# A change to a kernel

A Trainium2 kernel in raw Bass. Each change is traced through the code before it is run; then its result is given, and at the end why.

## The inputs

The reference program's inputs, by name, type and shape:

~~~text
x: float32 [8, 100, 256]
ctx_1024: float32 [8, 361, 256]
L0_attn_Win_f: float32 [1024, 256]
L0_attn_convw_f: float32 [512, 4]
L0_attn_convb_f: float32 [512]
L0_attn_Wx_f: float32 [80, 512]
L0_attn_Wdt_f: float32 [512, 16]
L0_attn_bdt_f: float32 [512]
L0_attn_Alog_f: float32 [512, 32]
L0_attn_Dp_f: float32 [512]
L0_attn_Wout_f: float32 [256, 512]
L0_attn_ln_g_f: float32 [256]
L0_attn_ln_b_f: float32 [256]
L0_attn_Win_b: float32 [1024, 256]
L0_attn_convw_b: float32 [512, 4]
L0_attn_convb_b: float32 [512]
L0_attn_Wx_b: float32 [80, 512]
L0_attn_Wdt_b: float32 [512, 16]
L0_attn_bdt_b: float32 [512]
L0_attn_Alog_b: float32 [512, 32]
L0_attn_Dp_b: float32 [512]
L0_attn_Wout_b: float32 [256, 512]
L0_attn_ln_g_b: float32 [256]
L0_attn_ln_b_b: float32 [256]
L0_attn_Wfuse: float32 [256, 512]
L0_attn_bfuse: float32 [256]
L0_xattn_Wv: float32 [256, 256]
L0_xattn_Wk: float32 [256, 256]
L0_xattn_Wq: float32 [256, 256]
L0_xattn_Wo: float32 [256, 256]
L0_xattn_bo: float32 [256]
L0_ffn_Wg: float32 [256, 8]
L0_ffn_W1: float32 [8, 256, 1024]
L0_ffn_b1: float32 [8, 1024]
L0_ffn_W2: float32 [8, 1024, 256]
L0_ffn_b2: float32 [8, 256]
L0_ffn_Ws1: float32 [256, 1024]
L0_ffn_bs1: float32 [1024]
L0_ffn_Ws2: float32 [1024, 256]
L0_ffn_bs2: float32 [256]
~~~

## The kernel

This version passes the check below. Parts that the changes do not touch are left out, as marked.

~~~python
from contextlib import ExitStack
import numpy as np
import concourse.bass as bass
from concourse import mybir
F32 = mybir.dt.float32
F32R = mybir.dt.float32r
BF16 = mybir.dt.bfloat16
I32 = mybir.dt.int32
U32 = mybir.dt.uint32
ALU = mybir.AluOpType
ACT = mybir.ActivationFunctionType
AX = mybir.AxisListType
P = 128
B, L, D = 8, 100, 256
T = B * L
KD = D // P
DI = 2 * D
CT = DI // P
N = 32
R = D // 16
TAPS = 4
S = 361
KT = -(-S // P)
SE = S + S % 2
SL = S - (KT - 1) * P
H = 16
HD = D // H
HT = H // KD
F = 1024
FT = F // P
E = 8
# ... lines 32 to 35 left out
Q = 2
BQ = B // Q
TQ = T // Q
DIRS = 2
PADS = 4
# ... lines 41 to 50 left out
SCALED_SLOTS, SB_DECAYS = 2, 2
# ... lines 52 to 55 left out
GROUPS = H // 2
# ... lines 57 to 71 left out
SHARED_LAG, HIDDEN_SLOTS, FETCHED_EARLY = 2, 4, 2
ROUTE_CONSTS = 16
KEY_BANK, HEAD_BANK = 7, 6
# ... lines 75 to 85 stand in the diff
SILU_EARLY = 2
MIX_EARLY = ((0, 0), (0, 1), (0, 2), (0, 3), (1, 0), (1, 1))
# ... lines 88 to 92 left out
V_TAP, V_CONVB, V_BDT, V_D, V_ALOG = 0, TAPS, TAPS + 1, TAPS + 2, TAPS + 3
# ... lines 94 to 109 left out
def products_of(d):
    early = [("z", c) for c in range(CT) if d == 0 and c < SILU_EARLY]
# ... lines 112 to 117 left out
def bank_jobs():
    jobs = []
# ... lines 120 to 142 left out
    turns(0, 1)
    jobs.append((("fuse", 0), "v"))
# ... lines 145 to 155 stand in the diff
    return jobs
JOBS = bank_jobs()
JOB = {key: n for n, (key, _) in enumerate(JOBS)}
# ... lines 159 to 161 left out
def decoder_layer(nc, x, ctxT, winT, wxT, wdtT, woutT, vec, ln_g, ln_b, wfuseT, bfuse,
                  wqT, wkT, wvT, woT, bo, wg, w1, b1, w2, b2, out):
    stack = ExitStack()
    with stack:
        def sb(name, shape, dt=F32, scope=stack):
            return scope.enter_context(nc.sbuf_tensor(name, shape, dt))
        def sem(name):
# ... lines 169 to 176 stand in the diff
        xn_tok = sb("xn_tok", [L, B, D])
        stats = sb("stats", [L, DIRS * B, 6])
# ... lines 179 to 201 left out
        early = ExitStack()
# ... lines 203 to 223 left out
        rows_dram = [nc.dram_tensor(f"rows{d}", [2, N, T], F32, kind="Internal").ap() for d in range(DIRS)]
        mixer.close()
        late = ExitStack()
        mix_pair = [[(dt_sb, dtu)[h // 2][d][0:L, 2 * (h % 2):2 * (h % 2) + 2, 0:D] for h in range(B // 2)]
                    for d in range(DIRS)]
# ... lines 229 to 236 stand in the diff
        wq_sb, wk_sb, wv_sb, wo_sb = (sb(n, [P, KD, D], scope=attn) for n in ("wq_sb", "wk_sb", "wv_sb", "wo_sb"))
        wk_part, wv_part = ([sb(f"{w}_{n}", [P, KD, D], F32R, scope=attn) for n in "hl"] for w in ("wk", "wv"))
        v_sb = [sb(f"v{r}", [P, KT, H // PAR, VW], scope=attn) for r in range(2)]
        probs = [sb(f"probs{r}", [L, 2, KT * P], scope=attn) for r in range(2)]
# ... lines 241 to 248 left out
        def in_place(name, shape):
            with ExitStack() as first:
                raw = sb(f"{name}_raw", shape, scope=first)
# ... lines 252 to 259 left out
        before = sb("before", [L, L], BF16, scope=moe)
# ... lines 261 to 272 left out
        xn3_part = [sb(f"xn3_{n}", [P, KD, T], F32R, scope=moe) for n in "hl"]
# ... lines 274 to 316 left out
        mixw_in = sem("mixw_in")
        bias_in = sem("bias_in")
# ... lines 319 to 324 stand in the diff
        route_consts = sem("route_consts")
        blanks_stored = sem("blanks_stored")
# ... lines 327 to 363 left out
        job_done = sem("job_done")
        copied = {"a": sem("copied_by_act"), "v": sem("copied_by_dve")}
# ... lines 366 to 399 left out
        y_summed = sem("y_summed")
        last_product = sem("last_product")
# ... lines 402 to 409 stand in the diff
        k_high = sem("k_high")
        kv_split = sem("kv_split")
        ctx_split = sem("ctx_split")
        k_done = sem("k_done")
        v_done = sem("v_done")
        k_copied = sem("k_copied")
        v_copied = sem("v_copied")
        scores_ready = sem("scores_ready")
# ... lines 418 to 437 left out
        def bank(key):
            shift = FIRST_BANK + (len(MIX_EARLY) if JOB[key] > LAST_OF_MIXER else 0)
            return ps[:, (JOB[key] + shift) % 8, :]
        def job_bank_free(eng, key):
            before = JOB[key] - 8
            if before >= 0:
                eng.wait_ge(copied[OWNER[before]], COPIED[before])
        def job_result(eng, key):
            eng.wait_ge(job_done, JOB[key] + 1)
        def job_copied(eng, key):
            eng.wait_ge(copied[OWNER[JOB[key]]], COPIED[JOB[key]])
        def chunk(q):
            return slice(q * TQ, (q + 1) * TQ)
        def pair(h):
            return slice(2 * h, 2 * h + 2)
        def tile(k):
            return slice(k * P, (k + 1) * P)
        def head_at(pos):
# ... lines 456 to 461 stand in the diff
            return probsT[g // 2 % 2][g % 2 * 2 + i]
        def turned_probs_free(eng, b, g):
            step = STEPS_OF * b + g // 2
            if step >= 2:
                eng.wait_ge(pv_done, step - 1)
# ... lines 467 to 478 left out
        def _(sp):
# ... lines 480 to 499 left out
            def load_row(to, signal, which, i):
                d, q, _, n = place(i)
                sp.dma_start(to[:], rows_dram[d][which, n:n + 1, chunk(q)].rearrange("o t -> (o t)")
                             .partition_broadcast(P)).then_inc(signal, 16)
# ... lines 504 to 511 left out
            for i in range(STEPS):
# ... lines 513 to 516 left out
                if on_pool(ahead) and ahead < STEPS:
                    if ahead // POOL_EVERY >= B_SLOTS:
# ... lines 519 to 528 stand in the diff
                             w1[at].rearrange("e (k p) f -> p (e k) f", p=P)).then_inc(signal, 16)
                sp.dma_start(to[:, B1_AT:WP], b1[at].rearrange("e p f -> p (e f)")).then_inc(signal, 16)
# ... lines 531 to 536 stand in the diff
            sp.dma_start(b1_shared[:], b1[E]).then_inc(shared_in, 16)
            sp.dma_start(shared_raw[:, W2_AT:B1_AT].rearrange("p (f d) -> p f d", f=FT),
# ... lines 539 to 554 stand in the diff
                if turn > 0:
                    sp.wait_ge(tile_silu, FT * turn)
# ... lines 557 to 575 left out
            sp.dma_start(out.rearrange("b l d -> (b l) d"), sums[FIRST_ROW:FIRST_ROW + T]).then_inc(out_stored, 16)
            sp.wait_ge(out_stored, 16)
        @block.gpsimd
        def _(pool):
            made = 0
            def fill(t, value):
                nonlocal made
                nc.gpsimd.memset(t, value).then_inc(consts, 1)
                made += 1
                pool.wait_ge(consts, made)
            def where(t, compare, value, base, pattern, step):
                nonlocal made
                nc.gpsimd.affine_select(out=t, in_=t, compare_op=compare, fill=value, base=base, pattern=pattern,
                                        channel_multiplier=step).then_inc(consts, 1)
                made += 1
# ... lines 591 to 599 stand in the diff
            fill(row_sel[:], 0.0)
            for part in range(3):
                where(row_sel[:], ALU.not_equal, 1.0, -part * N, [[-1, N]], 1)
# ... lines 603 to 607 left out
            def pool_inflow(i):
                d, q, cp, _ = place(i)
# ... lines 610 to 617 left out
            def state_times_c(i):
# ... lines 619 to 621 left out
                nc.gpsimd.tensor_tensor(st, st, c_row[i % C_SLOTS][:].unsqueeze(1).broadcast_to([P, CP, TQ]),
                                        ALU.mult).then_inc(product_ready, 1)
            pool.wait_ge(dtu_ready, DIRS * CT)
            for i in range(STEPS - 1):
                if on_pool(i + POOL_AHEAD) and i + POOL_AHEAD < STEPS:
                    pool_inflow(i + POOL_AHEAD)
# ... lines 628 to 658 stand in the diff
                ins.then_inc(route_consts, 1)
# ... lines 660 to 673 left out
            constant(nc.gpsimd.affine_select(out=up_to[:], in_=up_to[:], compare_op=ALU.is_ge, fill=0.0, base=0,
                                             pattern=[[1, E], [-1, E]], channel_multiplier=0))
            constant(nc.gpsimd.iota(level[:], [[P, LEVELS]], base=0, channel_multiplier=0,
# ... lines 677 to 682 stand in the diff
            constant(nc.gpsimd.tensor_tensor(shared_out, shared_out, share[:].broadcast_to([P, FT * D]), ALU.mult))
# ... lines 684 to 697 stand in the diff
                nc.gpsimd.tensor_tensor(low[:], hidden_raw[u % HIDDEN_SLOTS][:], high[:].bitcast(F32), ALU.subtract
# ... lines 699 to 735 left out
        def _(act):
# ... lines 737 to 740 left out
            def copy_out(key, dst, src, func=ACT.Copy, **how):
                job_result(act, key)
                nc.scalar.activation(dst, src, func, **how).then_inc(copied["a"], 1)
# ... lines 744 to 888 left out
            def copy_mixed(d, k, q):
                j, key = d * KD + k, ("mixT", d, k, q)
                turn = reverse if d else seqs
                copy_out(key, seqs(xT[:, j, chunk(q)]), turn(bank(key)[:, 0:TQ]), ACT.Identity,
                         scale=lng_sb[:, j:j + 1], bias=lnb_sb[:, j:j + 1])
# ... lines 894 to 896 left out
            root(Q + MIX_NORMS, B + BQ)
# ... lines 898 to 920 stand in the diff
                    nc.scalar.activation(probs[g % 2][:, j, 0:S], ps[0:L, g % 2 * 2 + j, 0:S], ACT.Exp,
                                         bias=neg_max[:, r, h:h + 1], accum_out=mass[:, r, h:h + 1]
                                         ).then_inc(probs_ready, 1)
            def copy_probs(b, g):
                act.wait_ge(probsT_ready, GROUPS * b + (g + 1))
# ... lines 926 to 928 left out
            def attend_step(b, s):
                for g in (2 * s, 2 * s + 1):
                    if (b, g) == (B - 1, ROOT_AT):
                        root(2 * Q + MIX_NORMS + 1, 0, B - 1)
# ... lines 933 to 947 stand in the diff
            for k in range(KD):
                job_result(act, ("xn3T", k, 0))
# ... lines 950 to 956 left out
            for u in range(UNITS):
                q, ft = divmod(u, FT)
                raw = hidden_raw[u % HIDDEN_SLOTS]
# ... lines 960 to 965 left out
                nc.scalar.activation(hidden_part[u % HIDDEN_SLOTS][0][:], raw[:], ACT.Copy).then_inc(hidden_high, 1)
# ... lines 967 to 1010 left out
        def _(pe):
# ... lines 1012 to 1031 left out
            def three(to, w, x, first, last):
                for n, (i, j) in enumerate(((0, 0), (0, 1), (1, 0))):
                    mm = nc.tensor.matmul(to, w[i], x[j], start=(first and n == 0), stop=(last and n == 2))
                return mm
# ... lines 1036 to 1178 left out
            def turn_mixed(d, q):
                pe.wait_ge(xn_ready, B + (B if d == 0 else B + (q + 1) * BQ))
# ... lines 1181 to 1189 left out
            turn_mixed(0, 1)
            fuse(0)
# ... lines 1192 to 1198 stand in the diff
                    turned(("xn2T", k, q), lambda b: xn_tok[:, b, tile(k)])
            def queries(q):
                for k in range(KD):
# ... lines 1202 to 1262 stand in the diff
                        m, j, par = head_at(pos)
                        mm = nc.tensor.matmul(ps[j * QUAD:(j + 1) * QUAD, HEAD_BANK, m * L:(m + 1) * L],
                                              v_sb[r][0:size, kt, m * QUADS + j, par * HD:par * HD + QUAD],
                                              turned_probs(b, pos // 2, pos % 2)[0:size, kt * L:(kt + 1) * L],
                                              start=(par == 0 and kt == 0), stop=(par == PAR - 1 and kt == KT - 1))
# ... lines 1268 to 1280 stand in the diff
                                          stop=(m == KD - 1))
                mm.then_inc(wo_done, 1)
            def attend_step(b, s):
                for g in (2 * s, 2 * s + 1):
# ... lines 1285 to 1289 left out
                        weigh_values(before, before % 2, (s - 1) % STEPS_OF)
                    if b > 0 and g == MASS_AT:
# ... lines 1292 to 1318 stand in the diff
                for s in range(STEPS_OF):
                    attend_step(b, s)
            weigh_values(B - 1, (B - 1) % 2, STEPS_OF - 1)
            spread_mass(B - 1)
            def turn_x3(q):
                pe.wait_ge(xn_ready, (1 + DIRS + 1) * B + (q + 1) * BQ)
# ... lines 1325 to 1463 left out
        def _(dve):
# ... lines 1465 to 1483 left out
            def norm_root(at, size):
                nonlocal norms
                norms += 1
                cols = slice(at, at + size)
                dve.wait_ge(std_ready, norms)
                step(nc.vector.reciprocal(rstd[:, cols], std[:, cols]))
            def norm_apply(at, src, dst):
                nc.vector.tensor_scalar(dst, src, moments[:, at, 0:1], rstd[:, at:at + 1],
                                        ALU.subtract, ALU.mult).then_inc(xn_ready, 1)
# ... lines 1493 to 1508 left out
            def copy_out(key, dst, src):
                job_result(dve, key)
                nc.vector.tensor_copy(dst, src).then_inc(copied["v"], 1)
# ... lines 1512 to 1516 left out
            for q in range(Q):
                for k in range(KD):
                    job_copied(dve, ("xnT", k, q))
                    nc.vector.tensor_copy(seqs(xT[:, KD + k, chunk(q)]), reverse(xT[:, k, chunk(q)])
# ... lines 1521 to 1528 stand in the diff
                                                  ALU.mult)
                ins.then_inc(diag_ready, 1)
# ... lines 1531 to 1534 left out
            for d in range(DIRS):
                for c in range(CT):
# ... lines 1537 to 1540 left out
                    padded, to = u_pad[g % PADS], seqs(u_sb[d][:, c, :])
                    for k in range(TAPS - 1):
                        tap = vec_sb[d][:, c, V_TAP + k:V_TAP + k + 1]
                        ins = nc.vector.scalar_tensor_tensor(to, padded[:, :, k:k + L], tap, to, ALU.mult, ALU.add)
                        if k < TAPS - 2:
                            step(ins)
                    ins.then_inc(conv_ready, 1)
# ... lines 1548 to 1551 left out
            def step_size(d, c):
# ... lines 1553 to 1557 left out
                nc.vector.tensor_tensor(e, e, v, ALU.subtract).then_inc(soft_ready, 1)
                dve.wait_ge(soft_ready, g)
                nc.vector.tensor_tensor(l, l, e, ALU.add).then_inc(dt_ready, 1)
                dve.wait_ge(dt_ready, g)
                dve.wait_ge(u_ready, g)
                nc.vector.tensor_tensor(e, l, u_sb[d][:, c, :], ALU.mult).then_inc(dtu_ready, 1)
# ... lines 1564 to 1658 left out
            def copy_mixed(d, q):
# ... lines 1660 to 1662 left out
                nc.vector.tensor_scalar(seqs(xT[:, j, chunk(q)]), turn(bank(key)[:, 0:TQ]), lng_sb[:, j:j + 1],
                                        lnb_sb[:, j:j + 1], ALU.mult, ALU.add).then_inc(copied["v"], 1)
# ... lines 1665 to 1672 left out
            def add_fused(h):
                job_result(dve, ("fuse", h))
                x_pair = x_tok[:, pair(h), :].rearrange("l b d -> l (b d)")
                nc.vector.tensor_tensor(x_pair, x_pair, bank(("fuse", h))[0:L, :], ALU.add
                                        ).then_inc(copied["v"], 1)
            dve.wait_ge(bias_added, 1)
            for q in range(Q):
# ... lines 1680 to 1683 left out
                job_copied(dve, ("fuse", h))
# ... lines 1685 to 1710 stand in the diff
                                        AX.X, ALU.max, negate=True).then_inc(max_ready, 1)
            def copy_probs(b, g):
                dve.wait_ge(probsT_ready, GROUPS * b + (g + 1))
                turned_probs_free(dve, b, g)
                nc.vector.tensor_copy(turned_probs(b, g, 0)[:], ps[:, 4, 0:KT * L]).then_inc(probsT_copied[0], 1)
            def invert_mass(b):
                dve.wait_ge(probs_ready, 2 * GROUPS * (b + 1))
# ... lines 1718 to 1736 left out
            def add_attention(b):
# ... lines 1738 to 1740 left out
                nc.vector.tensor_tensor(x2, x2, ps[0:L, KEY_BANK, 0:D], ALU.add).then_inc(x2_ready, 1)
            def attend_step(b, s):
                nonlocal steps
                for g in (2 * s, 2 * s + 1):
# ... lines 1745 to 1764 left out
                    if (b, g) == (B - 1, ROOT_AT):
                        norm_root(0, B - 1)
                        for j in range(BQ):
# ... lines 1768 to 1788 stand in the diff
            for j in range(BQ, B - 1):
                norm_apply(j, x_tok[:, j, :], rows_src[:, j, 0:D])
            copy_heads(B - 1)
            normalise_heads(B - 1)
            for k in range(KD):
                dve.wait_ge(xn3_high, k + 1)
                nc.vector.tensor_tensor(xn3_part[1][:, k, chunk(0)], bank(("xn3T", k, 0))[:, 0:TQ],
                                        xn3_part[0][:, k, chunk(0)].bitcast(F32), ALU.subtract).then_inc(xn3_low[0], 1)
# ... lines 1797 to 1949 left out
        rows = np.concatenate([c.reshape(DI, -1) for c in columns], axis=1)
# ... lines 1951 to 1992 left out
~~~

## The check

Each version is built for the chip and then run in the instruction-level simulator with its race detector on. The run must end, and the outputs must be finite and agree with the reference within bounds. A version can fail by a data race, a semaphore race, a deadlock, NaN or inf, wrong values, a read of memory that it has not written, or a refusal by the build. The simulator fills memory that was never written with NaN and refuses most reads of bytes that still belong to an earlier tile.

## Change 1, to the kernel above

~~~diff
--- before.py
+++ after.py
@@ -75,11 +75,15 @@
 QUAD = 32
 PAR = QUAD // HD
 VW = 3 * HD
-HEAD_CONSTS = 5
-MASS_AT, PROJECT_AT, KEYS_AT, VALUES_AT = 1, 2, (3, 4), (5, 6)
+HEAD_CONSTS = 2
+MASS_AT, PROJECT_AT, VALUES_AT = 1, 2, (3, 4)
 QUADS = P // QUAD
-FIRST_KEYS, FIRST_VALUES = (0, 1), (4, 5)
-CONSTS = 10 + E
+BLOCK = P // 2
+STACKED = 3 * HD
+STACKS = H // 2
+KEYS_HIGH, KEYS_LOW, QUERIES_HIGH, QUERIES_LOW = (0, 1), 2, (0, 2), 1
+FIRST_BATCHES = 2
+CONSTS = 7 + E
 TURNS = 2
 MIXW, MOEW = 16 * 9, 16 * 2
 FIRST_BANK = 4
@@ -145,11 +149,20 @@
     turns(1, 1)
     for h in range(1, B // 2):
         jobs.append((("fuse", h), "v"))
+    for m in range(KD):
+        jobs.append((("kT", 0, m), "v"))
     for q in range(Q):
         for k in range(KD):
-            jobs.append((("xn2T", k, q), "v" if q else "a"))
+            jobs.append((("xn2T", k, q), "a"))
+        if q == 0:
+            jobs.append((("v", 0, 1), "a"))
+        else:
+            for m in range(KD):
+                jobs.append((("kT", 1, m), "v"))
         for m in range(KD):
             jobs.append((("qT", m, q), "v"))
+        for b, part in (((0, 0),), ((1, 1), (1, 0)))[q]:
+            jobs.append((("v", b, part), "v" if b else "a"))
     for q in range(Q):
         for k in range(KD):
             jobs.append((("xn3T", k, q), "v" if q else "a"))
@@ -169,8 +182,6 @@
             return stack.enter_context(nc.semaphore(name))
         ps = stack.enter_context(nc.psum_tensor("ps", [P, 8, BANK], F32))
         ident = sb("ident", [P, P])
-        head_mask = sb("head_mask", [P, HT])
-        par_mask = sb("par_mask", [P, PAR])
         one = sb("one", [P, 1])
         prefer = sb("prefer", [L, E])
         x_tok = sb("x_tok", [L, B, D])
@@ -229,8 +240,12 @@
         mix_tok = [[mix_pair[d][b // 2][:, b % 2, :] for b in range(B)] for d in range(DIRS)]
         attn = ExitStack()
         xn2T = sb("xn2T", [P, KD, T], scope=attn)
-        q_part = [[sb(f"q_{n}{i}", [P, KD, T], F32R, scope=attn) for n in "hl"] for i in range(PAR)]
-        kT_part = [[sb(f"kT_{n}{r}", [P, KD, SE], F32R, scope=attn) for n in "hl"] for r in range(2)]
+        q_part = [sb(f"q_{n}", [P, KD, T], F32R, scope=attn) for n in "hl"]
+        kT_part = [sb(f"kT_{n}", [P, KD, SE], F32R, scope=attn) for n in "hl"]
+        q_stack = sb("q_stack", [P, STACKS, T], F32R, scope=attn)
+        k_stack = [sb(f"k_stack{r}", [P, STACKS, SE], F32R, scope=attn) for r in range(2)]
+        q_rows = nc.dram_tensor("q_rows", [H, STACKED, T], F32, kind="Internal").ap()
+        k_rows = [nc.dram_tensor(f"k_rows{r}", [H, STACKED, SE], F32, kind="Internal").ap() for r in range(2)]
         probsT = [[sb(f"probsT{r}{j}", [P, KT * L], scope=attn) for j in range(QUADS)] for r in range(2)]
         ctx_sb = [sb(f"ctx{r}", [P, KD, S], scope=attn) for r in range(2)]
         ctx_part = [[sb(f"ctx_{n}{r}", [P, KD, SE], F32R, scope=attn) for n in "hl"] for r in range(2)]
@@ -319,6 +334,7 @@
         xT_reversed = sem("xT_reversed")
         gate_ready = sem("gate_ready")
         attnw_in = sem("attnw_in")
+        wo_in = sem("wo_in")
         ctx_in = [sem(f"ctx_in{r}") for r in range(2)]
         moew_in = sem("moew_in")
         shared_in = sem("shared_in")
@@ -402,8 +418,10 @@
         mix_done = sem("mix_done")
         mix_copied = sem("mix_copied")
         y_gated = sem("y_gated")
-        probs_zeroed = sem("probs_zeroed")
-        mask_ready = sem("mask_ready")
+        q_stored = sem("q_stored")
+        k_stored = [sem(f"k_stored_{n}") for n in ("high", "low")]
+        q_stacked = [sem(f"q_stacked{q}") for q in range(Q)]
+        k_stacked = [sem(f"k_stacked{r}") for r in range(2)]
         v_zeroed = sem("v_zeroed")
         inv_rows_ready = sem("inv_rows_ready")
         q_high = sem("q_high")
@@ -456,6 +474,38 @@
             m, rest = divmod(pos, HT)
             par, j = divmod(rest, P // QUAD)
             return m, j, par
+        def block_rows(i):
+            return slice(i * BLOCK, i * BLOCK + STACKED)
+        def keys_at(b, g):
+            if g == GROUPS - 1 and b + 2 < B:
+                return b + 2, 0
+            if g == 0 and 1 <= b < B - 1:
+                return b + 1, 1
+            return None
+        def values_at(b, g):
+            return (b + 1, VALUES_AT.index(g)) if g in VALUES_AT and 1 <= b < B - 1 else None
+        def keys_done(eng, b, m):
+            if b < FIRST_BATCHES:
+                job_result(eng, ("kT", b, m))
+            else:
+                eng.wait_ge(k_done, KD * (b - FIRST_BATCHES) + m + 1)
+        def keys_copied(eng, b, m):
+            if b < FIRST_BATCHES:
+                job_copied(eng, ("kT", b, m))
+            else:
+                eng.wait_ge(k_copied, KD * (b - FIRST_BATCHES) + m + 1)
+        def values_done(eng, b):
+            if b < FIRST_BATCHES:
+                job_result(eng, ("v", b, 0))
+            else:
+                eng.wait_ge(v_done, 2 * (b - FIRST_BATCHES) + 2)
+        def values_copied(eng, b):
+            if b < FIRST_BATCHES:
+                job_copied(eng, ("v", b, 0))
+            else:
+                eng.wait_ge(v_copied, 2 * (b - FIRST_BATCHES) + 2)
+        def key_tile(kt):
+            return slice(kt * P, min((kt + 1) * P, S))
         def group(b, g):
             return (b, b % 2, g) if g < GROUPS else (b + 1, (b + 1) % 2, g - GROUPS)
         def turned_probs(b, g, i):
@@ -519,10 +569,15 @@
                         sp.wait_ge(pool_inflow_ready, ahead // POOL_EVERY - B_SLOTS + 1)
                     load_b_row(ahead)
             job_result(sp, ("mix", DIRS - 1, B // 2 - 1))
-            for w_dram, w_sbuf in ((wqT, wq_sb), (wkT, wk_sb), (wvT, wv_sb), (woT, wo_sb)):
+            for w_dram, w_sbuf in ((wkT, wk_sb), (wvT, wv_sb), (wqT, wq_sb)):
                 sp.dma_start(w_sbuf[:], w_dram.rearrange("(k p) e -> p k e", p=P)).then_inc(attnw_in, 16)
             for b in range(2):
                 sp.dma_start(ctx_sb[b][:], ctxT[b].rearrange("(k p) s -> p k s", p=P)).then_inc(ctx_in[b], 16)
+            by_head = woT.rearrange("(m a j e) d -> a j e m d", a=PAR, j=QUADS, e=HD)
+            for j in range(QUADS):
+                for par in range(PAR):
+                    at = (j * PAR + par) * HD
+                    sp.dma_start(wo_sb[at:at + HD], by_head[par, j]).then_inc(wo_in, 16)
             def load_first(to, e, signal):
                 at = bass.ds(e, 1)
                 sp.dma_start(to[:, W1_AT:W2_AT].rearrange("p (k f) -> p k f", k=KD),
@@ -531,6 +586,35 @@
             def load_second(to, e, signal):
                 sp.dma_start(to[:, W2_AT:B1_AT].rearrange("p (f d) -> p f d", f=FT),
                              w2[bass.ds(e, 1)].rearrange("e (f p) d -> p (e f) d", p=P)).then_inc(signal, 16)
+            def store_part(rows, parts, at, signal):
+                for m in range(KD):
+                    heads = rows[m * HT:(m + 1) * HT, at * HD:(at + 1) * HD, :]
+                    sp.dma_start(heads, parts[:, m, :].bitcast(F32)).then_inc(signal, 16)
+            def store_keys(b):
+                r = b % 2
+                if b >= 2:
+                    sp.wait_ge(k_stacked[r], 16 * 2 * (b // 2))
+                sp.wait_ge(k_high, KD * (b + 1))
+                for at in KEYS_HIGH:
+                    store_part(k_rows[r], kT_part[0], at, k_stored[0])
+                keys_copied(sp, b, KD - 1)
+                store_part(k_rows[r], kT_part[1], KEYS_LOW, k_stored[1])
+            def store_queries(q):
+                rows, high, low = (t[:, :, chunk(q)] for t in (q_rows, *q_part))
+                sp.wait_ge(q_high, KD * (q + 1))
+                for at in QUERIES_HIGH:
+                    store_part(rows, high, at, q_stored)
+                job_copied(sp, ("qT", KD - 1, q))
+                store_part(rows, low, QUERIES_LOW, q_stored)
+            def load_context(b):
+                sp.wait_ge(ctx_split, 2 * (b - 1))
+                sp.dma_start(ctx_sb[b % 2][:], ctxT[b].rearrange("(k p) s -> p k s", p=P)).then_inc(ctx_in[b % 2], 16)
+            load_context(2)
+            store_keys(0)
+            store_queries(0)
+            store_keys(1)
+            load_context(3)
+            store_queries(1)
             job_copied(sp, ("fuse", B // 2 - 1))
             sp.dma_start(shared_raw[:, W1_AT:W2_AT].rearrange("p (k f) -> p k f", k=KD),
                          w1[E].rearrange("(k p) f -> p k f", p=P)).then_inc(shared_in, 16)
@@ -539,16 +623,15 @@
                          w2[E].rearrange("(f p) d -> p f d", p=P)).then_inc(shared_in, 16)
             sp.dma_start(wg_sb[:], wg.rearrange("(k p) e -> p k e", p=P)).then_inc(moew_in, 16)
             sp.dma_start(b2_sb[:], b2).then_inc(moew_in, 16)
+            for b in range(FIRST_BATCHES, B):
+                store_keys(b)
+                if b + 2 < B:
+                    load_context(b + 2)
             sp.wait_ge(route_consts, ROUTE_CONSTS)
             for rows in (slice(0, FIRST_ROW), slice(FIRST_ROW + T, ROWS)):
                 blanks = blank_rows[0:rows.stop - rows.start]
                 sp.dma_start(token_rows[rows], blanks).then_inc(blanks_stored, 16)
                 sp.dma_start(sums[rows], blanks[:, 0:D]).then_inc(blanks_stored, 16)
-            with sp.Fori(1, B // 2) as i:
-                for r in range(2):
-                    sp.wait_ge(ctx_split, 4 * i + (2 * r - 2))
-                    sp.dma_start(ctx_sb[r][:], ctxT[bass.ds(2 * i + r, 1)].rearrange("b (k p) s -> p (b k) s", p=P)
-                                 ).then_inc(ctx_in[r], 16)
             def load_weights(k):
                 r, turn = k % W_SLOTS, k - W_SLOTS + 1
                 e = sp.value_load(expert_of[0:1, k:k + 1], min_val=0, max_val=E - 1)
@@ -591,9 +674,6 @@
                 pool.wait_ge(consts, made)
             fill(ident[:], 0.0)
             where(ident[:], ALU.not_equal, 1.0, 0, [[-1, P]], 1)
-            fill(head_mask[:], HD ** -0.5)
-            where(head_mask[:], ALU.is_ge, 0.0, 0, [[-HD, HT]], 1)
-            where(head_mask[:], ALU.is_ge, 0.0, HD - 1, [[HD, HT]], -1)
             fill(one[:], 1.0)
             for e in range(E):
                 fill(prefer[:, e:e + 1], float(E - e))
@@ -628,31 +708,55 @@
                 state_times_c(i)
             def split_into(part, raw, done, count):
                 high, low = part
-                ones_of = one[:].unsqueeze(2) if len(raw.shape) == 3 else one[:]
+                ones_of = one[:]
+                for _ in raw.shape[2:]:
+                    ones_of = ones_of.unsqueeze(2)
                 nc.gpsimd.tensor_tensor(high, raw, ones_of.broadcast_to(raw.shape), ALU.mult).then_inc(done, 1)
                 pool.wait_ge(done, count + 1)
                 nc.gpsimd.tensor_tensor(low, raw, high.bitcast(F32), ALU.subtract).then_inc(done, 1)
-            def split_context(b, r, loads):
-                pool.wait_ge(ctx_in[r], 16 * loads)
-                if not isinstance(b, int) or b >= 2:
-                    pool.wait_ge(v_done, 2 * b - 2)
+            def split_context(b):
+                r = b % 2
+                pool.wait_ge(ctx_in[r], 16 * (b // 2 + 1))
+                if b >= 2:
+                    values_done(pool, b - 2)
                 split_into([part[:, :, 0:S] for part in ctx_part[r]], ctx_sb[r][:], ctx_split, 2 * b)
+            def load_stack(to, rows, signal):
+                for i in range(2):
+                    nc.gpsimd.dma_start(to[block_rows(i)], rows[i::2].rearrange("t r s -> r t s")).then_inc(signal, 16)
+            def stack_keys(b):
+                r = b % 2
+                if b >= 2:
+                    pool.wait_ge(scores_ready, GROUPS * (b - 1))
+                pool.wait_ge(k_stored[0], 16 * 4 * (b + 1))
+                pool.wait_ge(k_stored[1], 16 * 2 * (b + 1))
+                load_stack(k_stack[r], k_rows[r], k_stacked[r])
+            def stack_queries(q):
+                pool.wait_ge(q_stored, 16 * 6 * (q + 1))
+                load_stack(q_stack[:, :, chunk(q)], q_rows[:, :, chunk(q)], q_stacked[q])
             job_result(pool, ("mix", DIRS - 1, B // 2 - 1))
             for r in range(2):
                 nc.gpsimd.memset(v_sb[r][:], 0.0).then_inc(v_zeroed, 1)
-            pool.wait_ge(attnw_in, 16 * 4)
-            for n, (part, raw) in enumerate(((wk_part, wk_sb), (wv_part, wv_sb))):
-                split_into([t[:] for t in part], raw[:], kv_split, 2 * n)
+            pool.wait_ge(attnw_in, 16 * 3)
+            split_into([t[:] for t in wk_part], wk_sb[:], kv_split, 0)
+            heads_of = dict(a=PAR, j=QUADS, e=HD)
+            raw = wv_sb[:].rearrange("p k d -> p (k d)").rearrange("p (x a j e) -> p a x j e", **heads_of)
+            parts = [t[:].rearrange("p k d -> p (k d)").rearrange("p (x j a e) -> p a x j e", **heads_of)
+                     for t in wv_part]
+            for par in range(PAR):
+                split_into([t[:, par] for t in parts], raw[:, par], kv_split, 2 * (par + 1))
             for r in range(2):
                 for part in ctx_part[r]:
                     nc.gpsimd.memset(part[:, :, S:].bitcast(F32), 0.0).then_inc(kv_split, 1)
             for b in range(2):
-                split_context(b, b, 1)
-            for r in range(2):
-                nc.gpsimd.memset(probs[r][:, :, S:], 0.0).then_inc(probs_zeroed, 1)
+                split_context(b)
+            stack_keys(0)
+            stack_queries(0)
             pool.wait_ge(xn_ready, (1 + DIRS + 1) * B)
             nc.gpsimd.tensor_tensor(x_tok[:], x_tok[:], bias_tok[:, 1:2, :].broadcast_to([L, B, D]), ALU.add
                                     ).then_inc(bias_added, 1)
+            stack_keys(1)
+            split_context(2)
+            stack_queries(1)
             set_up = 0
             def constant(ins):
                 nonlocal set_up
@@ -677,6 +781,8 @@
                                     allow_small_or_imprecise_dtypes=True))
             constant(nc.gpsimd.iota(tile_no[:], [[1, TILES]], base=0, channel_multiplier=0,
                                     allow_small_or_imprecise_dtypes=True))
+            split_context(3)
+            stack_keys(2)
             pool.wait_ge(shared_in, W1_LOADED + 16)
             shared_out = shared_raw[:, W2_AT:B1_AT]
             constant(nc.gpsimd.memset(share[:], SHARED))
@@ -684,14 +790,10 @@
             assert set_up == ROUTE_CONSTS
             for n, cols in enumerate((slice(W1_AT, W2_AT), slice(W2_AT, B1_AT))):
                 split_into([part[:, cols] for part in shared_part], shared_raw[:, cols], shared_split, 2 * n)
-            split_context(2, 0, 2)
-            def prepare(b, r, next_loads):
-                split_context(b + 1, 1 - r, next_loads)
-            job_copied(pool, ("qT", KD - 1, Q - 1))
-            with pool.Fori(1, B // 2 - 1) as i:
-                prepare(2 * i, 0, i + 1)
-                prepare(2 * i + 1, 1, i + 2)
-            prepare(B - 2, 0, B // 2)
+            for b in range(3, B):
+                if b > 3:
+                    split_context(b)
+                stack_keys(b)
             def low_hidden(u):
                 high, low = hidden_part[u % HIDDEN_SLOTS]
                 pool.wait_ge(hidden_high, u + 1)
@@ -898,23 +1000,42 @@
             copy_mixed(1, 0, 1)
             def high_queries(m, q):
                 job_result(act, ("qT", m, q))
-                for i in range(PAR):
-                    ins = nc.scalar.activation(q_part[i][0][:, m, chunk(q)], bank(("qT", m, q))[:, 0:TQ],
-                                               ACT.Identity, scale=par_mask[:, i:i + 1])
-                ins.then_inc(q_high, 1)
-            act.wait_ge(mask_ready, 1)
+                nc.scalar.activation(q_part[0][:, m, chunk(q)], bank(("qT", m, q))[:, 0:TQ], ACT.Copy,
+                                     scale=HD ** -0.5).then_inc(q_high, 1)
+            def high_keys(b, m):
+                keys_done(act, b, m)
+                if b:
+                    act.wait_ge(k_stored[0], 16 * 4 * b)
+                src = bank(("kT", b, m))[:, 0:SE] if b < FIRST_BATCHES else ps[:, KEY_BANK, 0:SE]
+                nc.scalar.activation(kT_part[0][:, m, :], src, ACT.Copy).then_inc(k_high, 1)
+            def first_values(part):
+                size, tiles = ((P, (0, 1)), (SL, (2,)))[part]
+                job_result(act, ("v", 0, part))
+                for n, kt in enumerate(tiles):
+                    to = v_sb[0][0:size, kt].rearrange("p h (c e) -> p h c e", e=HD)[:, :, 0:VW // HD:2, :]
+                    ins = nc.scalar.activation(to, bank(("v", 0, part))[0:size, n * D:(n + 1) * D].rearrange(
+                        "p (h c e) -> p h c e", c=PAR, e=HD), ACT.Copy)
+                ins.then_inc(copied["a"], 1)
             root(Q + MIX_NORMS + 1, 0)
+            for m in range(KD):
+                high_keys(0, m)
             for k in range(KD):
                 copy_out(("xn2T", k, 0), xn2T[:, k, chunk(0)], bank(("xn2T", k, 0))[:, 0:TQ])
             root(Q + MIX_NORMS + 2, BQ)
+            act.wait_ge(v_zeroed, 2)
+            first_values(1)
             for m in range(KD):
                 high_queries(m, 0)
-            def high_keys(b, r, m, at=KEY_BANK):
-                act.wait_ge(k_done, 2 * b + (m + 1))
-                nc.scalar.activation(kT_part[r][0][:, m, :], ps[:, at, 0:SE], ACT.Copy).then_inc(k_high, 1)
+            first_values(0)
+            for k in range(KD):
+                copy_out(("xn2T", k, 1), xn2T[:, k, chunk(1)], bank(("xn2T", k, 1))[:, 0:TQ])
+            for m in range(KD):
+                high_keys(1, m)
+            for m in range(KD):
+                high_queries(m, 1)
             def exponentials(b, r, g):
                 act.wait_ge(max_ready, GROUPS * b + (g + 1))
-                if not isinstance(b, int) or GROUPS * b + g >= 2:
+                if GROUPS * b + g >= 2:
                     act.wait_ge(probsT_ready, GROUPS * b + (g - 1))
                 for j in range(2):
                     h = 2 * g + j
@@ -933,15 +1054,10 @@
                     copy_probs(b, g)
                     if group(b, g + 2)[0] < B:
                         exponentials(*group(b, g + 2))
-                    if g in KEYS_AT and b + 1 < B:
-                        high_keys(b + 1, (b + 1) % 2, KEYS_AT.index(g))
-            for m in range(KD):
-                high_keys(0, 0, m, FIRST_KEYS[m])
-            act.wait_ge(probs_zeroed, 2)
+                    if keys_at(b, g):
+                        high_keys(*keys_at(b, g))
             exponentials(0, 0, 0)
             exponentials(0, 0, 1)
-            for m in range(KD):
-                high_queries(m, 1)
             for b in range(B):
                 for s in range(STEPS_OF):
                     attend_step(b, s)
@@ -1192,7 +1308,7 @@
             turn_mixed(1, 1)
             for h in range(1, B // 2):
                 fuse(h)
-            pe.wait_ge(attnw_in, 16 * 4)
+            pe.wait_ge(attnw_in, 16 * 3)
             def turn_x2(q):
                 pe.wait_ge(xn_ready, (1 + DIRS) * B + (q + 1) * BQ)
                 for k in range(KD):
@@ -1202,61 +1318,73 @@
                     job_copied(pe, ("xn2T", k, q))
                 for m in range(KD):
                     product(("qT", m, q), P, TQ, [(wq_sb[:, k, tile(m)], xn2T[:, k, chunk(q)]) for k in range(KD)])
-            def keys(b, r, m, at=KEY_BANK):
+            def keys(b, m):
                 if m == 0:
                     pe.wait_ge(ctx_split, 2 * b + 2)
-                    if not isinstance(b, int) or b > 1:
+                if b < FIRST_BATCHES:
+                    key = ("kT", b, m)
+                    job_bank_free(pe, key)
+                    to, done = bank(key)[:, 0:SE], job_done
+                else:
+                    to, done = ps[:, KEY_BANK, 0:SE], k_done
+                    if m == 0:
+                        values_copied(pe, b - 1)
+                    else:
+                        keys_copied(pe, b, m - 1)
+                for k in range(KD):
+                    mm = three(to, [part[:, k, tile(m)] for part in wk_part],
+                               [part[:, k, :] for part in ctx_part[b % 2]], k == 0, k == KD - 1)
+                mm.then_inc(done, 1)
+            def values(b, part):
+                if b < FIRST_BATCHES:
+                    key = ("v", b, part)
+                    job_bank_free(pe, key)
+                    to, done = bank(key), job_done
+                else:
+                    to, done = ps[:, KEY_BANK, :], v_done
+                    if part == 0:
                         pe.wait_ge(x2_ready, b - 1)
-                elif at == KEY_BANK:
-                    pe.wait_ge(k_copied, 2 * b + m)
-                for k in range(KD):
-                    mm = three(ps[:, at, 0:SE], [part[:, k, tile(m)] for part in wk_part],
-                               [part[:, k, :] for part in ctx_part[r]], k == 0, k == KD - 1)
-                mm.then_inc(k_done, 1)
-            def values(b, r, part, at=KEY_BANK):
-                if at == KEY_BANK:
-                    if part == 0:
-                        pe.wait_ge(k_copied, 2 * b + KD)
                     else:
-                        pe.wait_ge(v_copied, 2 * b + part)
+                        pe.wait_ge(v_copied, 2 * (b - FIRST_BATCHES) + part)
                 for kt in ((0, 1), (2,))[part]:
                     size = P if kt < KT - 1 else SL
                     for k in range(KD):
-                        mm = three(ps[0:size, at, kt % 2 * D:(kt % 2 + 1) * D],
-                                   [part[:, k, kt * P:kt * P + size] for part in ctx_part[r]],
+                        mm = three(to[0:size, kt % 2 * D:(kt % 2 + 1) * D],
+                                   [part[:, k, kt * P:kt * P + size] for part in ctx_part[b % 2]],
                                    [part[:, k, :] for part in wv_part], k == 0, k == KD - 1)
-                mm.then_inc(v_done, 1)
+                mm.then_inc(done, 1)
             def scores(b, r, g):
-                m = 2 * g // HT
-                if g % (GROUPS // KD) == 0:
-                    pe.wait_ge(k_copied, 2 * b + (m + 1))
-                if not isinstance(b, int) or GROUPS * b + g >= 2:
+                if g == 0:
+                    pe.wait_ge(k_stacked[r], 16 * 2 * (b // 2 + 1))
+                    if b % BQ == 0:
+                        pe.wait_ge(q_stacked[b // BQ], 16 * 2)
+                if GROUPS * b + g >= 2:
                     pe.wait_ge(probs_ready, 2 * GROUPS * b + (2 * g - 2))
-                for n, (hi, lo) in enumerate(((0, 0), (0, 1), (1, 0))):
-                    for i in range(2):
-                        _, j, par = head_at(2 * g + i)
-                        rows = slice(j * QUAD, (j + 1) * QUAD)
-                        mm = nc.tensor.matmul(ps[0:L, g % 2 * 2 + i, 0:SE],
-                                              q_part[par][hi][rows, m, b * L:(b + 1) * L],
-                                              kT_part[r][lo][rows, m, :], start=(n == 0), stop=(n == 2))
+                for i in range(2):
+                    mm = nc.tensor.matmul(ps[0:L, g % 2 * 2 + i, 0:SE],
+                                          q_stack[block_rows(i), g, b * L:(b + 1) * L],
+                                          k_stack[r][block_rows(i), g, :], start=True, stop=True)
                 mm.then_inc(scores_ready, 1)
             def turn_probs(b, g):
                 pe.wait_ge(probs_ready, 2 * GROUPS * b + (2 * g + 2))
-                if not isinstance(b, int) or GROUPS * b + g >= 1:
+                if GROUPS * b + g >= 1:
                     for by in probsT_copied:
                         pe.wait_ge(by, GROUPS * b + g)
                 for j in range(2):
                     for kt in range(KT):
-                        mm = nc.tensor.transpose(ps[:, 4 + j, kt * L:(kt + 1) * L], probs[g % 2][:, j, tile(kt)],
-                                                 ident[0:L, 0:L])
+                        cols = key_tile(kt)
+                        mm = nc.tensor.transpose(ps[0:cols.stop - cols.start, 4 + j, kt * L:(kt + 1) * L],
+                                                 probs[g % 2][:, j, cols], ident[0:L, 0:L])
                 mm.then_inc(probsT_ready, 1)
             def weigh_values(b, r, s):
                 for by in probsT_copied:
                     pe.wait_ge(by, GROUPS * b + 2 * s + 2)
                 if s == 0:
-                    pe.wait_ge(v_copied, 2 * b + 2)
+                    values_copied(pe, b)
                     if b > 0:
                         pe.wait_ge(heads_ready, b)
+                    else:
+                        values_copied(pe, 1)
                 for kt in range(KT):
                     size = P if kt < KT - 1 else SL
                     for pos in range(QUADS * s, QUADS * (s + 1)):
@@ -1268,13 +1396,14 @@
                 mm.then_inc(pv_done, 1)
             def spread_mass(b):
                 pe.wait_ge(inv_rows_ready, KD * (b + 1))
-                if b + 1 < B:
-                    pe.wait_ge(v_copied, 2 * b + 4)
+                if b + 2 < B:
+                    keys_copied(pe, b + 2, KD - 1)
                 for m in range(KD):
                     mm = nc.tensor.matmul(ps[:, KEY_BANK, m * L:(m + 1) * L],
                                           inv_rows[:, tile(m)], ident[0:L, 0:L], start=True, stop=True)
                 mm.then_inc(mass_spread, 1)
             def project_heads(b):
+                pe.wait_ge(wo_in, 16 * H // KD)
                 pe.wait_ge(headsT_copied, b + 1)
                 for m in range(KD):
                     mm = nc.tensor.matmul(ps[0:L, KEY_BANK, 0:D], headsT[:, m, :], wo_sb[:, m, :], start=(m == 0),
@@ -1292,27 +1421,28 @@
                         spread_mass(b - 1)
                     if b > 0 and g == PROJECT_AT:
                         project_heads(b - 1)
-                    if b + 1 < B and g in KEYS_AT:
-                        keys(b + 1, (b + 1) % 2, KEYS_AT.index(g))
-                    if b + 1 < B and g in VALUES_AT:
-                        values(b + 1, (b + 1) % 2, VALUES_AT.index(g))
+                    if keys_at(b, g):
+                        keys(*keys_at(b, g))
+                    if values_at(b, g):
+                        values(*values_at(b, g))
+            pe.wait_ge(kv_split, 6 + 4)
+            for m in range(KD):
+                keys(0, m)
             turn_x2(0)
+            values(0, 1)
             queries(0)
-            pe.wait_ge(kv_split, 4 + 4)
-            for m in range(KD):
-                keys(0, 0, m, FIRST_KEYS[m])
+            values(0, 0)
             turn_x2(1)
             for m in range(KD):
-                job_copied(pe, ("qT", m, 0))
-            pe.wait_ge(k_copied, KD)
-            scores(0, 0, 0)
-            scores(0, 0, 1)
+                keys(1, m)
+            queries(1)
             for k in range(KD):
                 job_copied(pe, ("xn2T", k, 1))
-            for part in range(2):
-                values(0, 0, part, FIRST_VALUES[part])
-            queries(1)
-            pe.wait_ge(v_copied, 2)
+            scores(0, 0, 0)
+            keys_copied(pe, 1, KD - 1)
+            scores(0, 0, 1)
+            for part in (1, 0):
+                values(1, part)
             for m in range(KD):
                 job_copied(pe, ("qT", m, 1))
             for b in range(B):
@@ -1521,8 +1651,6 @@
                                           ).then_inc(xT_reversed, 1)
             dve.wait_ge(vec_in, 16 * DIRS)
             dve.wait_ge(consts, HEAD_CONSTS)
-            nc.vector.tensor_reduce(par_mask[:], head_mask[:].rearrange("p (j r) -> p r j", r=PAR), AX.X, ALU.add
-                                    ).then_inc(mask_ready, 1)
             for d in range(DIRS):
                 for c in range(CT):
                     ins = nc.vector.tensor_scalar(diag_d[d][:, c, :], ident[:], vec_sb[d][:, c, V_D:V_D + 1], None,
@@ -1685,26 +1813,30 @@
                 norm_x(q)
             def low_queries(m, q):
                 dve.wait_ge(q_high, q * KD + m + 1)
-                for i in range(PAR):
-                    ins = nc.vector.scalar_tensor_tensor(
-                        q_part[i][1][:, m, chunk(q)], bank(("qT", m, q))[:, 0:TQ], par_mask[:, i:i + 1],
-                        q_part[i][0][:, m, chunk(q)].bitcast(F32), ALU.mult, ALU.subtract)
-                ins.then_inc(copied["v"], 1)
-            dve.wait_ge(mask_ready, 1)
-            for m in range(KD):
-                low_queries(m, 0)
-            def low_keys(b, r, m, at=KEY_BANK):
-                dve.wait_ge(k_high, 2 * b + (m + 1))
-                nc.vector.tensor_tensor(kT_part[r][1][:, m, :], ps[:, at, 0:SE],
-                                        kT_part[r][0][:, m, :].bitcast(F32), ALU.subtract).then_inc(k_copied, 1)
-            def copy_values(b, r, part, at=KEY_BANK):
-                dve.wait_ge(v_done, 2 * b + (part + 1))
+                nc.vector.scalar_tensor_tensor(
+                    q_part[1][:, m, chunk(q)], bank(("qT", m, q))[:, 0:TQ], HD ** -0.5,
+                    q_part[0][:, m, chunk(q)].bitcast(F32), ALU.mult, ALU.subtract).then_inc(copied["v"], 1)
+            def low_keys(b, m):
+                dve.wait_ge(k_high, KD * b + m + 1)
+                if b:
+                    dve.wait_ge(k_stored[1], 16 * 2 * b)
+                early = b < FIRST_BATCHES
+                src = bank(("kT", b, m))[:, 0:SE] if early else ps[:, KEY_BANK, 0:SE]
+                nc.vector.tensor_tensor(kT_part[1][:, m, :], src, kT_part[0][:, m, :].bitcast(F32), ALU.subtract
+                                        ).then_inc(copied["v"] if early else k_copied, 1)
+            def copy_values(b, part):
                 size, tiles = ((P, (0, 1)), (SL, (2,)))[part]
+                if b < FIRST_BATCHES:
+                    job_result(dve, ("v", b, part))
+                    src, done = bank(("v", b, part)), copied["v"]
+                else:
+                    dve.wait_ge(v_done, 2 * (b - FIRST_BATCHES) + part + 1)
+                    src, done = ps[:, KEY_BANK, :], v_copied
                 for n, kt in enumerate(tiles):
-                    to = v_sb[r][0:size, kt].rearrange("p h (c e) -> p h c e", e=HD)[:, :, 0:VW // HD:2, :]
-                    ins = nc.vector.tensor_copy(to, ps[0:size, at, n * D:(n + 1) * D].rearrange(
+                    to = v_sb[b % 2][0:size, kt].rearrange("p h (c e) -> p h c e", e=HD)[:, :, 0:VW // HD:2, :]
+                    ins = nc.vector.tensor_copy(to, src[0:size, n * D:(n + 1) * D].rearrange(
                         "p (h c e) -> p h c e", c=PAR, e=HD))
-                ins.then_inc(v_copied, 1)
+                ins.then_inc(done, 1)
             def maxima(b, r, g):
                 dve.wait_ge(scores_ready, GROUPS * b + (g + 1))
                 nc.vector.tensor_reduce(neg_max[:, r, 2 * g:2 * g + 2], ps[0:L, g % 2 * 2:g % 2 * 2 + 2, 0:S],
@@ -1768,21 +1900,23 @@
                             norm_apply(j, x_tok[:, j, :], rows_src[:, j, 0:D])
                     if g == GROUPS - 1:
                         invert_mass(b)
-                    if b + 1 < B and g in KEYS_AT:
-                        low_keys(b + 1, (b + 1) % 2, KEYS_AT.index(g))
-                    if b + 1 < B and g in VALUES_AT:
-                        copy_values(b + 1, (b + 1) % 2, VALUES_AT.index(g))
+                    if keys_at(b, g):
+                        low_keys(*keys_at(b, g))
+                    if values_at(b, g):
+                        copy_values(*values_at(b, g))
             for m in range(KD):
-                low_keys(0, 0, m, FIRST_KEYS[m])
-            for k in range(KD):
-                copy_out(("xn2T", k, 1), xn2T[:, k, chunk(1)], bank(("xn2T", k, 1))[:, 0:TQ])
+                low_keys(0, m)
+            for m in range(KD):
+                low_queries(m, 0)
+            for m in range(KD):
+                low_keys(1, m)
+            for m in range(KD):
+                low_queries(m, 1)
             maxima(0, 0, 0)
             maxima(0, 0, 1)
             dve.wait_ge(v_zeroed, 2)
-            for part in range(2):
-                copy_values(0, 0, part, FIRST_VALUES[part])
-            for m in range(KD):
-                low_queries(m, 1)
+            for part in (1, 0):
+                copy_values(1, part)
             for b in range(B):
                 for s in range(STEPS_OF):
                     attend_step(b, s)
~~~

### Trace

1. The hunks, in order.
 - Constants: `HEAD_CONSTS` 5→2, `CONSTS` 10→7 plus E; new `BLOCK`=64, `STACKED`=48, `STACKS`=8.
 - `bank_jobs`: kT and v of batches 0 and 1 become rotating PSUM jobs.
 - Buffers: masks go; `q_part` and `kT_part` shrink; `q_stack`, `k_stack`, DRAM `q_rows` and `k_rows` arrive.
 - Semaphores: `wo_in`, `q_stored`, `k_stored`, `q_stacked`, `k_stacked` added; `probs_zeroed`, `mask_ready` removed.
 - SP: wo loaded by head; `store_keys`, `store_queries`, `load_context`.
 - Pool: permuted wv split, stacking DMAs, unrolled context splits.
 - ACT, PE, DVE: single high/low q and k, one 48-row score matmul per head, shorter last transpose, KEY_BANK (7) schedule moved.

2. Constants. Pool's first two counted operations are `fill(ident)` and `where(ident)`. DVE's `consts` wait of 2 covers `ident`. Three mask operations leave, so 10−3=7 agrees.

3. Job order. The new jobs are kT0×2, xn2T×2, v(0,1), qT×2, v(0,0): 8; then xn2T×2, kT1×2, qT×2, v(1,1), v(1,0): 8. The old count was 8, so later banks keep their residue. PE issues in exactly this order. ACT copies xn2T, v(0,1), v(0,0), xn2T; DVE copies kT0, qT, kT1, qT, v(1,1), v(1,0). Both match the owner lists.

4. Banks. The omitted lines hide the starting residue; the old waits before scores in banks 0–3 imply qT of chunk 0 at 2 and 3, hence a start of 0. The second eight then put xn2T at 0,1, kT1 at 2,3, qT at 4,5 and v(1) at 6,7. `scores(0,0,0)` follows `job_copied(pe, ("xn2T", k, 1))`; `scores(0,0,1)` follows `keys_copied(pe, 1, KD - 1)`; the loop follows the qT copies. HEAD_BANK 6 is covered by `values_copied(pe, 1)` in `weigh_values(0)`.

5. KEY_BANK trips. b=0,g=7: keys(2,0) after `values_copied(1)`. b=1: keys(2,1) at g=0 after the copy of m=0, spread at 1 after both key copies, project at 2, values(2) at 3 and 4 after `x2_ready`≥1. b=6 has keys(7,1) and values(7), and no keys at g=7. At b=7, `spread_mass(6)` has lost its explicit `v_copied` wait. Does v(7,1) still own bank 7? `turn_probs(7,0)` waits `probsT_copied` for 56, and DVE's `copy_probs(6,7)` comes after `copy_values(7,1)` in a strict FIFO, so the bank has been read.

6. Head permutation. `rows[i::2]` makes position 2g+i the natural head. `head_at` splits rest into par=rest//4, j=rest%4. The wv split maps source `(x a j e)` to `(x j a e)`, and wo maps woT's `(m a j e)` to partition (2j+par)·16+e. All three agree. Query slots are high, low, high and key slots high, high, low, so the products are hh, lh and hl.

7. Operand rules. Score rows are 0:48 and 64:112, legal row-tile starts; the two row tiles write different banks. The stacking DMA goes from F32 DRAM to F32R SBUF and is therefore a cast, which the Trainium skill's DMA page ties to GpSimd; it is issued there. SP stores use `.bitcast(F32)`, so they do not cast. `store_part` pairs [8,16,n] with [128,n]: equal element counts and order; whether the builder accepts unequal shapes is not shown.

8. Unwritten bytes. The third transpose writes 105 partitions, while `copy_probs` reads 128. Banks 4 and 5 held qT over all 128 partitions and 400 columns, beyond column 300, and the PSUM page says clearing bits keeps data. The values are finite and `[0:size]` discards them.

9. Space. New stacks: 25600+23168=48768 B; saved: 12800+5792=18592 B; growth 30176 B per partition. The total cannot be formed from the printed allocations.

10. Keys through DRAM. Each batch has 4 high stores (64) and 2 low stores (32). `high_keys(b)` waits 64b and `low_keys(b)` waits 32b, so batch b+1's stores cannot be issued before batch b's counts are full. `k_rows[r]` reuse waits `k_stacked` for 32·(b//2). `stack_keys(b)` waits scores through batch b−2. `kT_part[0]` overwritten while DVE subtracts? For b=1, PE's bank reuse at turn_x2(1) requires kT0 copied; for b=2, `values_copied(1)` follows `low_keys(1)` on DVE.

11. Deadlock over SP and Pool. SP: context 2 (ctx_split≥2), keys 0, queries 0, keys 1, context 3, queries 1. Pool: splits 0 and 1, stack keys 0, queries 0, bias, keys 1, split 2, queries 1, constants, split 3, keys 2. Scores(2,0) at b=1,g=6 needs stack_keys(2), fed by keys(2,1) at b=1,g=0. `store_keys(2)` comes after the shared loads, which do not wait on Pool's later constants. Split 4 needs v_done≥2 and context 4; keys(4,0) at b=2,g=7 follows. No cycle shows.

12. Context and values. `split_context(2)` waits `job_result` of v(0,0), PE's last read of `ctx_part[0]` for batch 0. `v_sb[0]` is rewritten for batch 2 only after values at b=1,g=3, past weigh_values(0,3).

13. Queries through DRAM. `store_queries` issues 6 DMAs on one `q_stored` (96 per chunk). `stack_queries(0)` does `pool.wait_ge(q_stored, 16 * 6 * (q + 1))`, that is 96. Can chunk 1's increments arrive before chunk 0's are complete? Chunk 1's stores need `q_high`≥4 and a place after `store_keys(1)` and `load_context(3)` on SP.

14. Testing that. `high_queries(m,1)` waits only `job_result`; PE's `queries(1)` waits xn2T copies and bank frees; `store_keys(1)` waits `k_high` and kT copies, which chain back to `k_stored`, never to `q_stored`. No line on SP, ACT, PE or DVE before chunk 1's stores waits on `q_stored`. Unlike `k_stored` in step 10, nothing fences the two chunks.

15. Same queue as an order? The DMA page says completion is not FIFO per issuing engine, and warns that two DMAs in flight sharing a semaphore can satisfy the earlier count early. Four chunk 1 high stores can add up to 64 while chunk 0's low stores lack theirs. The wait for 96 can thus be met by different increments, and `q_rows` chunk 0 can be read before it is written. The delay between the chunks is long, so values would usually be right.

16. Remaining: `wo_in` 16·16//2=128 equals 8 loads; `kv_split` 6+4=10 equals Pool's increments; `attnw_in` 48 equals three loads. These agree.

17. Ranking. The only unclosed ordering is `q_stored`, a semaphore race in form, with the dependent DRAM read behind it. Space and the unequal DMA shapes remain unproved. The forecast is a semaphore race; if the detector takes one queue's DMAs as ordered, the version would likely pass.

Verdict before the run: it fails with a semaphore race (chance of passing: 46 in 100).

### Result

The version failed with a semaphore race.

~~~text
SemaphoreRace: SP (I-695) increments semaphore 212:q_stored from 96 to 112 and is not ordered after Pool (I-2156)'s wait for it >= 96, which can be met by SP (I-677) (incremented it to 16), SP (I-678) (incremented it to 32), SP (I-679) (incremented it to 48), SP (I-680) (incremented it to 64), SP (I-682) (incremented it to 80), SP (I-683) (incremented it to 96) and also by SP (I-678) (incremented it to 32), SP (I-679) (incremented it to 48), SP (I-680) (incremented it to 64), SP (I-682) (incremented it to 80), SP (I-683) (incremented it to 96) and this update: on hardware the wait may pass after either.
~~~

## Trying a fix

Steps 13 to 15 found this fault. SP's I-677 to I-683 are chunk 0's six stores, counting `q_stored` to 96; Pool's I-2156 is `stack_queries(0)`; I-695 is a chunk 1 store. A repair can order chunk 1's stores after all six increments; SP can wait for them without another semaphore.

~~~diff
--- before.py
+++ after.py
@@ -602,4 +602,6 @@
             def store_queries(q):
                 rows, high, low = (t[:, :, chunk(q)] for t in (q_rows, *q_part))
+                if q:
+                    sp.wait_ge(q_stored, 16 * 6 * q)
                 sp.wait_ge(q_high, KD * (q + 1))
                 for at in QUERIES_HIGH:
~~~

SP issues chunk 1's stores only after `q_stored` reaches 96, so their increments follow all those that Pool's first wait counts. The new wait needs only six DMAs already issued, so it closes no cycle. The `k_stored`, `k_stacked` and `ctx_in` counts already have such fences. The remaining risk is a fault hidden behind this one, such as a memory reuse resting on left-out lines. Passing is more likely than not. Chance of passing: 70 in 100.

The patched version passed the check.

The run confirms that one wait on SP, `sp.wait_ge(q_stored, 16 * 6 * q)`, removes the reported race; the patched version was not run on a chip. The patch cures the fault; what it gives up is that chunk 1's query stores, and what SP issues after them, can no longer overlap unfinished chunk 0 stores. The text of the try says "I-677 to I-683 are chunk 0's six stores"; that range has seven numbers, and the message does not list I-681.

## Why change 1 failed

The deciding rule is in the Trainium skill's DMA page: completion is not FIFO per issuing engine, and DMAs in flight on one semaphore can fill each other's counts. Before the change, queries stayed in SBUF, passed on by engine copies, so no such count existed.

A run on a chip could go wrong: Pool may load `q_rows` chunk 0 before a store has landed. The work that SP issues between the chunks likely makes that rare; no run here measures it.

The trace in hindsight. Steps 13 to 15 decided the verdict and hold. Step 9's growth leaves out the removed `head_mask` and `par_mask`, 32+8=40 B. Since the version was built and simulated, step 7's unequal DMA shapes and step 9's space are settled as accepted. Step 10's fences on `k_stored` hold on recount (64 and 32 per batch), and the patched version passed with them untouched. Step 4's starting bank rested on left-out lines.

To carry over. When a change stores successive chunks by DMA on one semaphore, check for each wait on a partial total that the next chunk's increments are ordered after that wait, or after all the increments that it counts; SP queue order does not supply that.
